# Pacing of the embedding-row gathers on the GpSimd queue with scratch fills

A Trainium2 kernel in raw Bass, reviewed for correctness before it was run.

## The reference

~~~python
import numpy as np
import jax
import jax.numpy as jnp
def _softmax(x, axis=-1):
    return jax.nn.softmax(x, axis=axis)
def _gelu(x):
    return jax.nn.gelu(x, approximate=True)
def _silu(x):
    return jax.nn.silu(x)
def _sigmoid(x):
    return jax.nn.sigmoid(x)
def _layernorm(x, axis=-1, eps=1e-05):
    m = jnp.mean(x, axis=axis, keepdims=True)
    v = jnp.var(x, axis=axis, keepdims=True)
    return (x - m) / jnp.sqrt(v + eps)
def _scatter_add(tgt, idx, src, axis=0):
    return tgt.at[idx].add(src)
def _segment_sum(src, seg, n):
    return jax.ops.segment_sum(src, seg, n)
kernel_name = 'mk_dlrm_tower_d1_rec_r8_dbd913'
def setup_inputs(seed: int=0):
    np.random.seed(seed)
    _w = jnp.asarray
    def _rec_inputs():
        import jax
        import jax.numpy as jnp
        _tk = jax.random.key(seed)
        ids = jnp.stack([jax.random.randint(jax.random.fold_in(_tk, 200 + f), (2048,), 0, v, jnp.int32) for f, v in enumerate([12500, 1250, 12500, 125000, 12500, 12500, 1000, 12500, 1000, 1250, 12500, 1000, 1000, 1000, 1000, 1250, 1250, 1250, 1250, 1250, 1250, 1000, 1000, 1250, 1000, 1000])], axis=1)
        tbl_0 = 0.05 * jax.random.normal(jax.random.fold_in(_tk, 500 + 0), (12500, 128), jnp.float32)
        tbl_1 = 0.05 * jax.random.normal(jax.random.fold_in(_tk, 500 + 1), (1250, 128), jnp.float32)
        tbl_2 = 0.05 * jax.random.normal(jax.random.fold_in(_tk, 500 + 2), (12500, 128), jnp.float32)
        tbl_3 = 0.05 * jax.random.normal(jax.random.fold_in(_tk, 500 + 3), (125000, 128), jnp.float32)
        tbl_4 = 0.05 * jax.random.normal(jax.random.fold_in(_tk, 500 + 4), (12500, 128), jnp.float32)
        tbl_5 = 0.05 * jax.random.normal(jax.random.fold_in(_tk, 500 + 5), (12500, 128), jnp.float32)
        tbl_6 = 0.05 * jax.random.normal(jax.random.fold_in(_tk, 500 + 6), (1000, 128), jnp.float32)
        tbl_7 = 0.05 * jax.random.normal(jax.random.fold_in(_tk, 500 + 7), (12500, 128), jnp.float32)
        tbl_8 = 0.05 * jax.random.normal(jax.random.fold_in(_tk, 500 + 8), (1000, 128), jnp.float32)
        tbl_9 = 0.05 * jax.random.normal(jax.random.fold_in(_tk, 500 + 9), (1250, 128), jnp.float32)
        tbl_10 = 0.05 * jax.random.normal(jax.random.fold_in(_tk, 500 + 10), (12500, 128), jnp.float32)
        tbl_11 = 0.05 * jax.random.normal(jax.random.fold_in(_tk, 500 + 11), (1000, 128), jnp.float32)
        tbl_12 = 0.05 * jax.random.normal(jax.random.fold_in(_tk, 500 + 12), (1000, 128), jnp.float32)
        tbl_13 = 0.05 * jax.random.normal(jax.random.fold_in(_tk, 500 + 13), (1000, 128), jnp.float32)
        tbl_14 = 0.05 * jax.random.normal(jax.random.fold_in(_tk, 500 + 14), (1000, 128), jnp.float32)
        tbl_15 = 0.05 * jax.random.normal(jax.random.fold_in(_tk, 500 + 15), (1250, 128), jnp.float32)
        tbl_16 = 0.05 * jax.random.normal(jax.random.fold_in(_tk, 500 + 16), (1250, 128), jnp.float32)
        tbl_17 = 0.05 * jax.random.normal(jax.random.fold_in(_tk, 500 + 17), (1250, 128), jnp.float32)
        tbl_18 = 0.05 * jax.random.normal(jax.random.fold_in(_tk, 500 + 18), (1250, 128), jnp.float32)
        tbl_19 = 0.05 * jax.random.normal(jax.random.fold_in(_tk, 500 + 19), (1250, 128), jnp.float32)
        tbl_20 = 0.05 * jax.random.normal(jax.random.fold_in(_tk, 500 + 20), (1250, 128), jnp.float32)
        tbl_21 = 0.05 * jax.random.normal(jax.random.fold_in(_tk, 500 + 21), (1000, 128), jnp.float32)
        tbl_22 = 0.05 * jax.random.normal(jax.random.fold_in(_tk, 500 + 22), (1000, 128), jnp.float32)
        tbl_23 = 0.05 * jax.random.normal(jax.random.fold_in(_tk, 500 + 23), (1250, 128), jnp.float32)
        tbl_24 = 0.05 * jax.random.normal(jax.random.fold_in(_tk, 500 + 24), (1000, 128), jnp.float32)
        tbl_25 = 0.05 * jax.random.normal(jax.random.fold_in(_tk, 500 + 25), (1000, 128), jnp.float32)
        _rk = jax.random.fold_in(_tk, 7)
        r_dense_x = -0.000514642 + 1.00011 * jax.random.normal(jax.random.fold_in(_rk, 101), (2048, 128), jnp.float32)
        W_top1 = 0.0456912 * jax.random.normal(jax.random.fold_in(_tk, 801), (479, 512), jnp.float32)
        W_top2 = 0.0441942 * jax.random.normal(jax.random.fold_in(_tk, 802), (512, 256), jnp.float32)
        W_top3 = 0.0625 * jax.random.normal(jax.random.fold_in(_tk, 803), (256, 1), jnp.float32)
        b_top1 = jnp.zeros((512,), jnp.float32)
        b_top2 = jnp.zeros((256,), jnp.float32)
        return (r_dense_x, ids, tbl_0, tbl_1, tbl_2, tbl_3, tbl_4, tbl_5, tbl_6, tbl_7, tbl_8, tbl_9, tbl_10, tbl_11, tbl_12, tbl_13, tbl_14, tbl_15, tbl_16, tbl_17, tbl_18, tbl_19, tbl_20, tbl_21, tbl_22, tbl_23, tbl_24, tbl_25, W_top1, b_top1, W_top2, b_top2, W_top3)
    r_dense_x, ids, tbl_0, tbl_1, tbl_2, tbl_3, tbl_4, tbl_5, tbl_6, tbl_7, tbl_8, tbl_9, tbl_10, tbl_11, tbl_12, tbl_13, tbl_14, tbl_15, tbl_16, tbl_17, tbl_18, tbl_19, tbl_20, tbl_21, tbl_22, tbl_23, tbl_24, tbl_25, W_top1, b_top1, W_top2, b_top2, W_top3 = _rec_inputs()
    def _L0_rec_setup():
        import jax, jax.numpy as jnp
        import numpy as np
        F = 26
        D = 128
        B = 2048
        _TRIU_I, _TRIU_J = np.triu_indices(F + 1, k=1)
        _TRIU_I = jnp.asarray(_TRIU_I)
        _TRIU_J = jnp.asarray(_TRIU_J)
        key = jax.random.key(seed)
        k1, k2 = jax.random.split(key)
        sparse_x = jax.random.normal(k1, (B, F, D), dtype=jnp.float32)
        dense_x = jax.random.normal(k2, (B, D), dtype=jnp.float32)
        return {'sparse_x': sparse_x, 'dense_x': dense_x}
    _L0_rec_all = _L0_rec_setup()
    _L0_rec_in = {k: v for k, v in _L0_rec_all.items() if k in ()}
    del _L0_rec_all
    return {'r_dense_x': r_dense_x, 'ids': ids, 'tbl_0': tbl_0, 'tbl_1': tbl_1, 'tbl_2': tbl_2, 'tbl_3': tbl_3, 'tbl_4': tbl_4, 'tbl_5': tbl_5, 'tbl_6': tbl_6, 'tbl_7': tbl_7, 'tbl_8': tbl_8, 'tbl_9': tbl_9, 'tbl_10': tbl_10, 'tbl_11': tbl_11, 'tbl_12': tbl_12, 'tbl_13': tbl_13, 'tbl_14': tbl_14, 'tbl_15': tbl_15, 'tbl_16': tbl_16, 'tbl_17': tbl_17, 'tbl_18': tbl_18, 'tbl_19': tbl_19, 'tbl_20': tbl_20, 'tbl_21': tbl_21, 'tbl_22': tbl_22, 'tbl_23': tbl_23, 'tbl_24': tbl_24, 'tbl_25': tbl_25, 'W_top1': W_top1, 'b_top1': b_top1, 'W_top2': W_top2, 'b_top2': b_top2, 'W_top3': W_top3}
def reference(r_dense_x, ids, tbl_0, tbl_1, tbl_2, tbl_3, tbl_4, tbl_5, tbl_6, tbl_7, tbl_8, tbl_9, tbl_10, tbl_11, tbl_12, tbl_13, tbl_14, tbl_15, tbl_16, tbl_17, tbl_18, tbl_19, tbl_20, tbl_21, tbl_22, tbl_23, tbl_24, tbl_25, W_top1, b_top1, W_top2, b_top2, W_top3):
    import jax
    import jax.numpy as jnp
    def _L0_rec_ref(sparse_x, dense_x):
        import jax, jax.numpy as jnp
        import numpy as np
        F = 26
        D = 128
        B = 2048
        _TRIU_I, _TRIU_J = np.triu_indices(F + 1, k=1)
        _TRIU_I = jnp.asarray(_TRIU_I)
        _TRIU_J = jnp.asarray(_TRIU_J)
        combined = jnp.concatenate([sparse_x, dense_x[:, None, :]], axis=1)
        interact = jnp.einsum('bfd,bgd->bfg', combined, combined)
        return interact[:, _TRIU_I, _TRIU_J]
    e = jnp.stack([tbl_0[ids[:, 0]], tbl_1[ids[:, 1]], tbl_2[ids[:, 2]], tbl_3[ids[:, 3]], tbl_4[ids[:, 4]], tbl_5[ids[:, 5]], tbl_6[ids[:, 6]], tbl_7[ids[:, 7]], tbl_8[ids[:, 8]], tbl_9[ids[:, 9]], tbl_10[ids[:, 10]], tbl_11[ids[:, 11]], tbl_12[ids[:, 12]], tbl_13[ids[:, 13]], tbl_14[ids[:, 14]], tbl_15[ids[:, 15]], tbl_16[ids[:, 16]], tbl_17[ids[:, 17]], tbl_18[ids[:, 18]], tbl_19[ids[:, 19]], tbl_20[ids[:, 20]], tbl_21[ids[:, 21]], tbl_22[ids[:, 22]], tbl_23[ids[:, 23]], tbl_24[ids[:, 24]], tbl_25[ids[:, 25]]], axis=1)
    z = _L0_rec_ref(e, r_dense_x)
    z = z.reshape(z.shape[0], -1)
    h = jnp.concatenate([z, r_dense_x], axis=1)
    h = jnp.maximum(h @ W_top1 + b_top1, 0.0)
    h = jnp.maximum(h @ W_top2 + b_top2, 0.0)
    y = h @ W_top3
    return y
_drawn_inputs = setup_inputs
def setup_inputs(seed=0):
    import zlib
    import numpy as np
    out = dict(_drawn_inputs(seed))
    spreads = {'b_top1': (0.0, 0.1), 'b_top2': (0.0, 0.1)}
    factors = {}
    for name, (base, spread) in spreads.items():
        noise = np.random.default_rng([zlib.crc32(name.encode()), seed]).standard_normal(out[name].shape)
        drawn = base * np.exp(spread * noise) if base else spread * noise
        out[name] = jnp.asarray(drawn.astype(out[name].dtype))
    for name, factor in factors.items():
        out[name] = (out[name] * factor).astype(out[name].dtype)
    return out
~~~

## The kernel before

This version passed the check below.

~~~python
from contextlib import ExitStack
import numpy as np
import concourse.bass as bass
from concourse import mybir
from concourse.alu_op_type import AluOpType as ALU
ACT = mybir.ActivationFunctionType
F32 = mybir.dt.float32
F32R = mybir.dt.float32r
I32 = mybir.dt.int32
P = 128
B = 2048
D = 128
F = 26
TILES = B // P
CT = 4
CS = CT * P
CHUNKS = TILES // CT
WT = 2
WINDOWS = CT // WT
Q = 32
QUADS = P // Q
ONE_HOT = [6, 8, 11, 12, 13, 14, 21, 22]
GATHERED = [f for f in range(F) if f not in ONE_HOT]
NO, NG = len(ONE_HOT), len(GATHERED)
ROWS = 1000
KT = 8
RP = ROWS // KT
DENSE = 26
ORDER = GATHERED + [DENSE] + ONE_HOT
NF = F + 1
GROUP = 4
GROUPS = [list(range(g, min(g + GROUP, NG))) for g in range(0, NG, GROUP)]
NGR = len(GROUPS)
GS = NF - 1
PK = (NF - 1) // 2
PAIRS = PK * NF
ZT = [(s, min(P, PAIRS - s)) for s in range(0, PAIRS, P)]
NZ = len(ZT)
H1, H2 = 512, 256
T1, T2 = H1 // P, H2 // P
MLP_USES = T1 + T2 + 1
RING = 8
UNITS = NO * KT
HALF = NO // 2
assert UNITS % RING == 0 and PAIRS == NF * (NF - 1) // 2
W0_USES = [("L", 0), ("L", 1), ("T", 0, 0), ("L", 2), ("T", 0, 1), ("L", 3), ("T", 0, 2), ("L", 4), ("T", 0, 3),
           ("L", 5), ("T", 0, 4), ("L", 6), ("T", 1, 0), ("L", 7), ("T", 1, 1), ("T", 1, 2), ("T", 1, 3), ("T", 1, 4)]
W1_USES = [("T", t, g) for t in range(WT, CT) for g in range(NGR)]
USES = W0_USES + W1_USES
NU = len(USES)
USE = {u: i for i, u in enumerate(USES)}
assert NU == NO + CT * NGR and NU % 2 == 0
def build(nc, t_, out):
    ctx = ExitStack()
    with ctx:
        def sb(name, shape, dt=F32):
            return ctx.enter_context(nc.sbuf_tensor(name, shape, dt))
        def pb(name, shape):
            return ctx.enter_context(nc.psum_tensor(name, shape, F32))
        def sem(name):
            return ctx.enter_context(nc.semaphore(name))
        gather_ids = sb("gather_ids", [P, TILES, NG], I32)
        rows = [sb(f"rows{t}", [P, NG, D]) for t in range(WT)]
        xt = sb("xt", [P, CS, NF])
        dense_x = sb("dense_x", [P, CS])
        ids = sb("ids", [P, NO, CS], I32)
        ids_from = ids[:, :, :].bitcast(F32)
        onehot = sb("onehot", [P, RING, CS], F32R)
        table = sb("table", [P, NO, 2, KT, D], F32R)
        first_i = sb("first_i", [P, 1], I32)
        first = sb("first", [P, 1])
        ident = sb("ident", [P, P])
        lower = sb("lower", [P, PK, PK])
        zs = sb("zs", [P, GS, Q])
        packed = [sb(f"packed{t}", [P, PK, NF]) for t in range(WT)]
        zt = sb("zt", [P, NZ + 1, CS])
        h1 = sb("h1", [P, T1, CS])
        h2 = zt
        w1 = sb("w1", [P, NZ + 1, H1])
        w2 = sb("w2", [P, T1, H2])
        cols = sb("cols", [P, T1 + T2 + T2])
        raw = [b[:, a:a + n, :].rearrange("p a s -> p (a s)").rearrange("p (k d) -> p k d", k=KT)
               for b, a, n in ((h1, 0, 2), (h1, 2, 2), (zt, 0, 2), (zt, 2, 2), (w1, 0, 2), (w1, 2, 2), (w2, 0, T1))]
        RAWS = len(raw)
        ps_tr = [pb(f"ps_tr{i}", [P, 512]) for i in range(2)]
        ps_gram = [pb(f"ps_gram{t}", [P, Q, Q]) for t in range(WT)]
        ps_mlp = pb("ps_mlp", [P, CS])
        ps_zt = pb("ps_zt", [P, CS])
        s_gids = sem("s_gids")
        s_ids = sem("s_ids")
        s_from = sem("s_from")
        s_densex = sem("s_densex")
        s_densez = sem("s_densez")
        s_rows = [[sem(f"s_rows{t}_{g}") for g in range(NGR)] for t in range(WT)]
        s_raw = [sem(f"s_raw{j}") for j in range(NO)]
        s_w = sem("s_w")
        s_cols = sem("s_cols")
        s_out = sem("s_out")
        s_ident = sem("s_ident")
        s_const = sem("s_const")
        s_first = sem("s_first")
        s_high = sem("s_high")
        s_low = sem("s_low")
        s_unit = sem("s_unit")
        s_unit_used = sem("s_unit_used")
        s_tr = sem("s_tr")
        s_evac = sem("s_evac")
        s_xdense = sem("s_xdense")
        s_gram = sem("s_gram")
        s_zero = sem("s_zero")
        s_zs = sem("s_zs")
        s_pack1 = sem("s_pack1")
        s_packed = sem("s_packed")
        s_ztps = sem("s_ztps")
        s_zt = sem("s_zt")
        s_mlp = sem("s_mlp")
        s_act = sem("s_act")
        s_carrier = {e: sem(f"s_carrier_{e}") for e in ("dve", "pool", "sp")}
        def later(c, t=0):
            return t > 0 or not isinstance(c, int) or c > 0
        def bank(what):
            return ps_tr[USE[what] % 2]
        def mlp_bank(n):
            return (ps_mlp, ps_zt)[n % 2]
        block = ctx.enter_context(nc.Block())
        @block.sync
        def _(sp):
            def load_ids(c):
                sp.dma_start(ids[:, :, :].rearrange("p a s -> p (a s)"),
                             t_["ids_onehot"][bass.ds(c, 1), :].to_broadcast([P, NO * CS])).then_inc(s_ids, 16)
            def load_dense_x(c):
                sp.dma_start(dense_x[:, :], t_["dense"][:, bass.ds(c * CS, CS)]).then_inc(s_densex, 16)
            def load_dense_z(c):
                sp.dma_start(zt[:, NZ, :], t_["dense"][:, bass.ds(c * CS, CS)]).then_inc(s_densez, 16)
            def send_y(c):
                sp.wait_ge(s_act, (c + 1) * MLP_USES)
                sp.sem_inc(s_carrier["sp"], 1)
                sp.dma_start(out.rearrange("(a n) o -> a (n o)", a=CHUNKS)[bass.ds(c, 1), :], h1[0:1, 0, :]
                             ).then_inc(s_out, 16)
            sp.dma_start(gather_ids[:, :, :], t_["ids_gather"].rearrange("p (t f) -> p t f", t=TILES)).then_inc(s_gids, 16)
            for j, f in enumerate(ONE_HOT):
                if j >= RAWS:
                    sp.wait_ge(s_low, j - RAWS + 1)
                sp.dma_start(raw[j % RAWS][0:RP, :, :], t_[f"tbl_{f}"].rearrange("(p k) d -> p k d", k=KT)
                             ).then_inc(s_raw[j], 16)
                if j == 0:
                    load_ids(0)
                    sp.dma_start(cols[:, :], t_["cols"]).then_inc(s_cols, 16)
                    load_dense_x(0)
            full = sum(n == P for _, n in ZT)
            sp.wait_ge(s_low, NO)
            sp.dma_start(w1[:, 0:full, :], t_["w1"][0:full * P, :].rearrange("(k p) n -> p k n", p=P)).then_inc(s_w, 16)
            sp.dma_start(w1[0:ZT[-1][1], full, :], t_["w1"][full * P:PAIRS, :]).then_inc(s_w, 16)
            sp.dma_start(w1[:, NZ, :], t_["w1"][PAIRS:PAIRS + D, :]).then_inc(s_w, 16)
            sp.dma_start(w2[:, :, :], t_["W_top2"].rearrange("(k p) n -> p k n", p=P)).then_inc(s_w, 16)
            load_dense_z(0)
            def ahead(c):
                sp.wait_ge(s_unit, (c + 1) * UNITS)
                sp.sem_inc(s_carrier["sp"], 1)
                load_ids(c + 1)
                sp.wait_ge(s_xdense, c + 1)
                sp.sem_inc(s_carrier["sp"], 1)
                load_dense_x(c + 1)
            def behind(c):
                sp.wait_ge(s_mlp, (c - 1) * MLP_USES + T1)
                sp.sem_inc(s_carrier["sp"], 1)
                load_dense_z(c)
                send_y(c - 1)
            ahead(0)
            with sp.Fori(1, CHUNKS - 1) as c:
                ahead(c)
                behind(c)
            behind(CHUNKS - 1)
            send_y(CHUNKS - 1)
            sp.wait_ge(s_out, 16 * CHUNKS)
        @block.gpsimd
        def _(pool):
            def gather(c, w):
                for t in range(w * WT, (w + 1) * WT):
                    for r, f in enumerate(GATHERED):
                        pool.indirect_dma_start(
                            rows[t % WT][:, r, :], None, t_[f"tbl_{f}"],
                            bass.IndirectOffsetOnAxis(ap=gather_ids[:, c * CT + t, r:r + 1], axis=0)
                        ).then_inc(s_rows[t % WT][r // GROUP], 16)
            pool.iota(first_i[:, :], pattern=[[0, 1]], base=0, channel_multiplier=-KT).then_inc(s_const, 1)
            pool.memset(ident[:, :], 0.0).then_inc(s_ident, 1)
            pool.memset(lower[:, :, :], 1.0).then_inc(s_const, 1)
            pool.wait_ge(s_ident, 1)
            pool.affine_select(out=ident[:, :], in_=ident[:, :], compare_op=ALU.not_equal, fill=1.0,
                               base=0, pattern=[[-1, P]], channel_multiplier=1).then_inc(s_ident, 1)
            pool.wait_ge(s_const, 2)
            pool.affine_select(out=lower[:, :, :], in_=lower[:, :, :], compare_op=ALU.is_gt, fill=0.0,
                               base=1, pattern=[[1, PK], [-1, PK]], channel_multiplier=0).then_inc(s_const, 1)
            pool.wait_ge(s_gids, 16)
            for c in range(CHUNKS):
                for w in range(WINDOWS):
                    if c + w > 0:
                        pool.wait_ge(s_tr, (c * WINDOWS + w) * WT * NGR)
                        pool.wait_ge(s_gram, (c * WINDOWS + w) * WT)
                        pool.sem_inc(s_carrier["pool"], 1)
                    gather(c, w)
        @block.vector
        def _(dve):
            def make_units(c, lo, hi):
                for u in range(lo, hi):
                    j, k = divmod(u, KT)
                    if later(c):
                        dve.wait_ge(s_unit_used, (c - 1) * UNITS + (UNITS + u - RING + 1))
                    elif u >= RING:
                        dve.wait_ge(s_unit_used, u - RING + 1)
                    nc.vector.tensor_scalar(onehot[0:RP, u % RING, :], ids_from[0:RP, j, :],
                                            float(k), None, ALU.is_equal).then_inc(s_unit, 1)
            def units_start(c):
                dve.wait_ge(s_from, (c + 1) * 2)
                make_units(c, 0, RING)
            def pack(c, t):
                dve.wait_ge(s_gram, c * CT + (t + 1))
                if later(c, t):
                    dve.wait_ge(s_packed, c * CT + t)
                    dve.sem_inc(s_carrier["dve"], 1)
                nc.vector.transpose(zs[:, :, :], ps_gram[t % WT][:, :, 0:GS].rearrange("p s g -> p g s")).then_inc(s_zs, 1)
                dve.wait_ge(s_zs, c * CT + (t + 1))
                if later(c) or t >= WT:
                    dve.wait_ge(s_ztps, c * CT + (t - WT + 1))
                nc.vector.tensor_copy(packed[t % WT][:, :, :], zs[:, GS - 1:GS - 1 - PK:-1, NF - 1::-1][:, :, 0:NF]
                                      ).then_inc(s_pack1, 1)
                dve.wait_ge(s_pack1, c * CT + (t + 1))
                dve.sem_inc(s_carrier["dve"], 1)
                nc.vector.copy_predicated(packed[t % WT][:, :, 0:PK], lower[:, :, :].bitcast(I32), zs[:, 0:PK, 0:PK]
                                          ).then_inc(s_packed, 1)
            for t in range(WT):
                nc.vector.memset(ps_gram[t][:, :, :], 0.0).then_inc(s_zero, 1)
            dve.wait_ge(s_const, 1)
            nc.vector.tensor_copy(first[:, :], first_i[:, :]).then_inc(s_first, 1)
            for j in range(NO):
                dve.wait_ge(s_high, j + 1)
                nc.vector.tensor_tensor(table[0:RP, j, 1, :, :], raw[j % RAWS][0:RP, :, :],
                                        table[0:RP, j, 0, :, :].bitcast(F32), ALU.subtract).then_inc(s_low, 1)
                if j == 0:
                    dve.wait_ge(s_from, 1)
                if j == HALF:
                    dve.wait_ge(s_from, 2)
                make_units(0, j * KT, (j + 1) * KT)
            dve.wait_ge(s_const, 3)
            def rest(c, more):
                for t in range(WT):
                    pack(c, t)
                if more:
                    units_start(c + 1)
                for t in range(WT, CT):
                    pack(c, t)
            rest(0, True)
            with dve.Fori(1, CHUNKS - 1) as c:
                make_units(c, RING, UNITS)
                rest(c, True)
            make_units(CHUNKS - 1, RING, UNITS)
            rest(CHUNKS - 1, False)
        @block.scalar
        def _(act):
            def high(j):
                act.wait_ge(s_raw[j], 16)
                nc.scalar.copy(table[0:RP, j, 0, :, :], raw[j % RAWS][0:RP, :, :]).then_inc(s_high, 1)
            def shift_ids(c, h):
                if h == 0:
                    act.wait_ge(s_ids, (c + 1) * 16)
                a = ids[0:RP, h * HALF:(h + 1) * HALF, :]
                nc.scalar.activation(a.bitcast(F32), a, ACT.Identity, bias=first[0:RP, :]).then_inc(s_from, 1)
            def evac_table(c, j):
                act.wait_ge(s_unit_used, c * UNITS + (j + 1) * KT)
                nc.scalar.copy(xt[:, :, NG + 1 + j], bank(("L", j))[:, :]).then_inc(s_evac, 1)
            def evac_dense(c):
                act.wait_ge(s_densex, (c + 1) * 16)
                nc.scalar.copy(xt[:, :, NG], dense_x[:, :]).then_inc(s_xdense, 1)
            def evac_group(c, t, g):
                act.wait_ge(s_tr, (c * CT + t) * NGR + (g + 1))
                n, a = len(GROUPS[g]), GROUPS[g][0]
                nc.scalar.copy(xt[:, t * P:(t + 1) * P, a:a + n].rearrange("p s f -> p f s"),
                               bank(("T", t, g))[:, 0:n * P].rearrange("p (f s) -> p f s", f=n)).then_inc(s_evac, 1)
            def evac_zt(c, t):
                act.wait_ge(s_ztps, c * CT + (t + 1))
                full = sum(n == P for _, n in ZT)
                nc.scalar.copy(zt[:, 0:full, t * P:(t + 1) * P],
                               ps_zt[:, 0:full * P].rearrange("p (k s) -> p k s", k=full))
                nc.scalar.copy(zt[0:ZT[-1][1], full, t * P:(t + 1) * P],
                               ps_zt[0:ZT[-1][1], full * P:(full + 1) * P]).then_inc(s_zt, 1)
            def relu1(c, j):
                act.wait_ge(s_mlp, c * MLP_USES + (j + 1))
                nc.scalar.activation(h1[:, j, :], mlp_bank(j)[:, :], ACT.Relu, bias=cols[:, j:j + 1]).then_inc(s_act, 1)
            def relu2(c, j):
                act.wait_ge(s_mlp, c * MLP_USES + (T1 + j + 1))
                nc.scalar.activation(h2[:, j, :], mlp_bank(T1 + j)[:, :], ACT.Relu, bias=cols[:, T1 + j:T1 + j + 1]
                                     ).then_inc(s_act, 1)
            def keep_y(c):
                act.wait_ge(s_mlp, (c + 1) * MLP_USES)
                nc.scalar.copy(h1[0:1, 0, :], mlp_bank(T1 + T2)[0:1, :]).then_inc(s_act, 1)
            def evac_use(c, u):
                if u[0] == "L":
                    evac_table(c, u[1])
                else:
                    evac_group(c, u[1], u[2])
            def window0(c):
                if later(c):
                    for t in range(WT, CT):
                        evac_zt(c - 1, t)
                    act.wait_ge(s_gram, c * CT)
                evac_dense(c)
                for u in W0_USES:
                    evac_use(c, u)
            def window1(c):
                if later(c):
                    for j in range(T1):
                        relu1(c - 1, j)
                        if j:
                            evac_group(c, WT, j - 1)
                    for j in range(T2):
                        relu2(c - 1, j)
                        evac_group(c, WT, T1 - 1 + j)
                    keep_y(c - 1)
                else:
                    for g in range(NGR):
                        evac_group(c, WT, g)
                for t in range(WT):
                    evac_zt(c, t)
                if later(c):
                    act.wait_ge(s_out, c * 16)
                for g in range(NGR):
                    evac_group(c, WT + 1, g)
            def next_ids(c):
                for h in range(2):
                    shift_ids(c + 1, h)
            high(0)
            act.wait_ge(s_first, 1)
            shift_ids(0, 0)
            high(1)
            high(2)
            shift_ids(0, 1)
            for j in range(3, NO):
                high(j)
            act.wait_ge(s_cols, 16)
            window0(0)
            next_ids(0)
            window1(0)
            with act.Fori(1, CHUNKS - 1) as c:
                window0(c)
                next_ids(c)
                window1(c)
            window0(CHUNKS - 1)
            window1(CHUNKS - 1)
            for t in range(WT, CT):
                evac_zt(CHUNKS - 1, t)
            for j in range(T1):
                relu1(CHUNKS - 1, j)
            for j in range(T2):
                relu2(CHUNKS - 1, j)
            keep_y(CHUNKS - 1)
        @block.tensor
        def _(pe):
            def bank_free(c, u):
                if later(c):
                    pe.wait_ge(s_evac, c * NU + (u - 1))
                elif u >= 2:
                    pe.wait_ge(s_evac, u - 1)
            def lookup(c, j):
                bank_free(c, USE["L", j])
                for k in range(KT):
                    pe.wait_ge(s_unit, c * UNITS + (j * KT + k + 1))
                    if not later(c) and k == 0:
                        pe.wait_ge(s_low, j + 1)
                    for part in range(2):
                        i = nc.tensor.matmul(bank(("L", j))[:, :], table[0:RP, j, part, k, :],
                                             onehot[0:RP, (j * KT + k) % RING, :],
                                             start=(k == 0 and part == 0), stop=(k == KT - 1 and part == 1))
                    i.then_inc(s_unit_used, 1)
            def turn(c, t, g):
                bank_free(c, USE["T", t, g])
                pe.wait_ge(s_rows[t % WT][g], (c * WINDOWS + (t // WT + 1)) * (16 * len(GROUPS[g])))
                for k, r in enumerate(GROUPS[g]):
                    i = nc.tensor.transpose(bank(("T", t, g))[:, k * P:(k + 1) * P], rows[t % WT][:, r, :], ident[:, :])
                i.then_inc(s_tr, 1)
            def gram(c, t):
                pe.wait_ge(s_evac, c * NU + (USE["T", t, NGR - 1] + 1))
                if t == 0:
                    pe.wait_ge(s_xdense, c + 1)
                if later(c) or t >= WT:
                    pe.wait_ge(s_zs, c * CT + (t - WT + 1))
                else:
                    pe.wait_ge(s_zero, WT)
                for s in range(Q):
                    for q in range(QUADS):
                        x = t * P + q * Q + s
                        i = nc.tensor.matmul(ps_gram[t % WT][q * Q:q * Q + GS, s, 0:GS], xt[:, x, 0:GS],
                                             xt[:, x, 1:NF], start=True, stop=True)
                i.then_inc(s_gram, 1)
            def turn_pairs(c, t):
                pe.wait_ge(s_packed, c * CT + (t + 1))
                if later(c, t):
                    pe.wait_ge(s_zt, c * CT + t)
                if t == 0 and later(c):
                    pe.wait_ge(s_act, c * MLP_USES)
                flat = packed[t % WT][:, :, :].rearrange("p k i -> p (k i)")
                for k, (a, n) in enumerate(ZT):
                    i = nc.tensor.transpose(ps_zt[0:n, k * P:(k + 1) * P], flat[:, a:a + n], ident[:, :])
                i.then_inc(s_ztps, 1)
            def mlp_bank_free(c, n):
                if n >= 2:
                    pe.wait_ge(s_act, c * MLP_USES + (n - 1))
            def layer1(c, j):
                if j == 0:
                    pe.wait_ge(s_zt, (c + 1) * CT)
                    pe.wait_ge(s_densez, (c + 1) * 16)
                mlp_bank_free(c, j)
                for k in range(NZ + 1):
                    n = ZT[k][1] if k < NZ else D
                    i = nc.tensor.matmul(mlp_bank(j)[:, :], w1[0:n, k, j * P:(j + 1) * P], zt[0:n, k, :],
                                         start=(k == 0), stop=(k == NZ))
                i.then_inc(s_mlp, 1)
            def layer2(c, j):
                pe.wait_ge(s_act, c * MLP_USES + T1)
                mlp_bank_free(c, T1 + j)
                for k in range(T1):
                    i = nc.tensor.matmul(mlp_bank(T1 + j)[:, :], w2[:, k, j * P:(j + 1) * P], h1[:, k, :],
                                         start=(k == 0), stop=(k == T1 - 1))
                i.then_inc(s_mlp, 1)
            def layer3(c):
                pe.wait_ge(s_act, c * MLP_USES + (T1 + T2))
                for k in range(T2):
                    i = nc.tensor.matmul(mlp_bank(T1 + T2)[0:1, :], cols[:, T1 + T2 + k:T1 + T2 + k + 1], h2[:, k, :],
                                         start=(k == 0), stop=(k == T2 - 1))
                i.then_inc(s_mlp, 1)
            def window0(c, before):
                if before is not None:
                    for t in range(WT, CT):
                        turn_pairs(before, t)
                for u in W0_USES:
                    if u[0] == "L":
                        lookup(c, u[1])
                    else:
                        turn(c, u[1], u[2])
                for t in range(WT):
                    gram(c, t)
            def window1(c, before):
                if before is not None:
                    for j in range(T1):
                        layer1(before, j)
                        if j:
                            turn(c, WT, j - 1)
                    for j in range(T2):
                        layer2(before, j)
                        turn(c, WT, T1 - 1 + j)
                    layer3(before)
                else:
                    for g in range(NGR):
                        turn(c, WT, g)
                for t in range(WT):
                    turn_pairs(c, t)
                for g in range(NGR):
                    turn(c, WT + 1, g)
                for t in range(WT, CT):
                    gram(c, t)
            pe.wait_ge(s_ident, 2)
            pe.wait_ge(s_cols, 16)
            window0(0, None)
            window1(0, None)
            pe.wait_ge(s_w, 16 * 4)
            with pe.Fori(1, CHUNKS) as c:
                window0(c, c - 1)
                window1(c, c - 1)
            for t in range(WT, CT):
                turn_pairs(CHUNKS - 1, t)
            for j in range(T1):
                layer1(CHUNKS - 1, j)
            for j in range(T2):
                layer2(CHUNKS - 1, j)
            layer3(CHUNKS - 1)
def pair_row(a, b):
    f, g = min(a, b), max(a, b)
    return f * NF - f * (f + 1) // 2 + (g - f - 1)
def kernel(**inputs):
    import concourse.bacc as bacc
    from concourse.bass_utils import run_bass_kernel_spmd
    nc = bacc.Bacc("TRN2", target_bir_lowering=False, num_devices=1)
    x = {name: np.ascontiguousarray(a) for name, a in inputs.items()}
    slots = [(i, k) if i < k else (NF - 1 - i, NF - k) for k in range(1, PK + 1) for i in range(NF)]
    perm = [pair_row(ORDER[f], ORDER[g]) for f, g in slots] + list(range(PAIRS, PAIRS + D))
    arrays = {name: x[name] for name in ["W_top2"] + [f"tbl_{f}" for f in range(F)]}
    arrays["w1"] = x["W_top1"][perm]
    arrays["dense"] = np.ascontiguousarray(x["r_dense_x"].T)
    arrays["cols"] = np.ascontiguousarray(np.concatenate(
        [x["b_top1"].reshape(T1, P), x["b_top2"].reshape(T2, P), x["W_top3"].reshape(T2, P)]).T)
    arrays["ids_gather"] = np.ascontiguousarray(
        x["ids"].reshape(TILES, P, F)[:, :, GATHERED].transpose(1, 0, 2)).reshape(P, TILES * NG)
    arrays["ids_onehot"] = np.ascontiguousarray(
        x["ids"].reshape(CHUNKS, CS, F)[:, :, ONE_HOT].transpose(0, 2, 1)).reshape(CHUNKS, NO * CS)
    t_ = {n: nc.dram_tensor(f"in_{n}", a.shape, mybir.dt.from_np(a.dtype), kind="ExternalInput").ap()
          for n, a in arrays.items()}
    out = nc.dram_tensor("out_y", (B, 1), F32, kind="ExternalOutput").ap()
    build(nc, t_, out)
    r = run_bass_kernel_spmd(nc, [{f"in_{n}": a for n, a in arrays.items()}], core_ids=[0])
    return r.results[0]["out_y"]
~~~

## The change

The GpSimd queue issues 288 indirect gathers back to back, and the change spaces them out. After each gather it runs `FILLS` = 8 memsets of a small scratch tile `pause`, so that descriptor work and gather traffic are spread over the chunk instead of arriving in bursts. The scratch tile holds no data that anything uses. The gathers, their semaphores and all the arithmetic stay as they were.

~~~diff
--- before.py
+++ after.py
@@ -39,8 +39,10 @@
 H1, H2 = 512, 256
 T1, T2 = H1 // P, H2 // P
 MLP_USES = T1 + T2 + 1
 RING = 8
+PAUSE = 128
+FILLS = 8
 UNITS = NO * KT
 HALF = NO // 2
 assert UNITS % RING == 0 and PAIRS == NF * (NF - 1) // 2
 W0_USES = [("L", 0), ("L", 1), ("T", 0, 0), ("L", 2), ("T", 0, 1), ("L", 3), ("T", 0, 2), ("L", 4), ("T", 0, 3),
@@ -78,8 +80,9 @@
         h2 = zt
         w1 = sb("w1", [P, NZ + 1, H1])
         w2 = sb("w2", [P, T1, H2])
         cols = sb("cols", [P, T1 + T2 + T2])
+        pause = sb("pause", [P, PAUSE])
         raw = [b[:, a:a + n, :].rearrange("p a s -> p (a s)").rearrange("p (k d) -> p k d", k=KT)
                for b, a, n in ((h1, 0, 2), (h1, 2, 2), (zt, 0, 2), (zt, 2, 2), (w1, 0, 2), (w1, 2, 2), (w2, 0, T1))]
         RAWS = len(raw)
         ps_tr = [pb(f"ps_tr{i}", [P, 512]) for i in range(2)]
@@ -107,8 +110,9 @@
         s_evac = sem("s_evac")
         s_xdense = sem("s_xdense")
         s_gram = sem("s_gram")
         s_zero = sem("s_zero")
+        s_pause = sem("s_pause")
         s_zs = sem("s_zs")
         s_pack1 = sem("s_pack1")
         s_packed = sem("s_packed")
         s_ztps = sem("s_ztps")
@@ -174,15 +178,19 @@
             send_y(CHUNKS - 1)
             sp.wait_ge(s_out, 16 * CHUNKS)
         @block.gpsimd
         def _(pool):
+            def rest_pool(n):
+                for _ in range(n):
+                    pool.memset(pause[:, :], 0.0).then_inc(s_pause, 1)
             def gather(c, w):
                 for t in range(w * WT, (w + 1) * WT):
                     for r, f in enumerate(GATHERED):
                         pool.indirect_dma_start(
                             rows[t % WT][:, r, :], None, t_[f"tbl_{f}"],
                             bass.IndirectOffsetOnAxis(ap=gather_ids[:, c * CT + t, r:r + 1], axis=0)
                         ).then_inc(s_rows[t % WT][r // GROUP], 16)
+                        rest_pool(FILLS)
             pool.iota(first_i[:, :], pattern=[[0, 1]], base=0, channel_multiplier=-KT).then_inc(s_const, 1)
             pool.memset(ident[:, :], 0.0).then_inc(s_ident, 1)
             pool.memset(lower[:, :, :], 1.0).then_inc(s_const, 1)
             pool.wait_ge(s_ident, 1)
~~~

## The check

The check is the build for the chip, then a run in the instruction-level simulator with its race detector on. The run must end, and the outputs must be finite and agree with the reference within bounds. The ways it can end:

A. it passes
B. a data race: two accesses to the same memory (SBUF, PSUM or DRAM) that nothing orders, a PSUM bank conflict among them
C. a semaphore race: a wait that different increments can meet, or an increment or clear that is not ordered with a wait and can change what the wait sees
D. deadlock or hang: instructions wait on each other for ever, whether the build finds the cycle, the simulator stops, or the run times out
E. NaN or inf turns up in an output or on the way
F. wrong values: finite, but they differ from the reference by more than the check allows
G. a read of memory that was never written or still holds another tile's data, or an access out of bounds
H. the build refuses the kernel: no space, an operand or instruction that the hardware rules do not allow, or a check of the builder such as low-precision accumulation
I. the chip stops the program with an error

## The review, before the run

**What is new.** The change adds one SBUF tensor, `pause` [128, 128] fp32, one semaphore, `s_pause`, and `rest_pool(FILLS)` after every `indirect_dma_start`. No other engine's stream is edited.

**SBUF space.** Bytes per partition:
- `gather_ids` 1152, `rows` 18432, `xt` 55296, `dense_x` 2048.
- `ids` 16384, `onehot` 16384, `table` 65536.
- `ident` 512, `lower` 676, `zs` 3328, `packed` 2808.
- `zt`, `h1` and `w1` 8192 each, `w2` 4096, `cols` 32, and 8 for `first_i` and `first`.

The sum is 211268, and 211780 with `pause`. The Trainium skill's SBUF page leaves about 208 KiB, or 212992, after the descriptor scratch. About 1.1 KiB remains even with small padding. This is tight but it fits.

**Semaphores.** The kernel declared 48 semaphores and now declares 49. `s_pause` reaches 16 tiles × 18 gathers × 8 = 2304. Nothing waits on it, so no wait can be met by the wrong increment. `s_carrier` is already a semaphore that is incremented and never awaited.

**Gather counts.** `s_rows[t][g]` still gains 16 per gather. `turn` waits for `(c * WINDOWS + (t // WT + 1)) * (16 * len(GROUPS[g]))`, which is one round per window. The fills do not touch these semaphores.

**Reuse of `rows`.** `pool.wait_ge(s_tr, (c * WINDOWS + w) * WT * NGR)` still precedes each window's gathers after the first window. For c=0, w=1 that is 10 increments, which are the ten `turn` calls of window 0. This is unchanged and safe.

**Deadlock.** The memsets wait on nothing. They only delay Pool, and everything downstream is gated by semaphores. The 2304 fills of 128 elements lengthen the run by hundreds of microseconds at most. DVE's use of the shared port can delay Pool but cannot block it for ever.

**Dtypes, reads, values.** An fp32 memset into SBUF on GpSimd is already used for `ident`. `pause` is never read, so no NaN or stale data can spread. The output arithmetic is identical.

**The doubtful place: `pause` itself.** `pool.memset(pause[:, :], 0.0).then_inc(s_pause, 1)` runs eight times in a row per gather. It always covers the same 512 bytes on all 128 partitions. No `pool.wait_ge(s_pause, ...)` stands between two fills.

Fill n+1 can therefore be issued before anything has observed fill n complete. The increment announces completion, but with no wait it orders nothing. The first pair, after the first gather of chunk 0, is already a write-after-write on the same bytes without a completion edge. The gather between groups of eight adds no edge either.

On silicon this is probably harmless, since each Q7 core writes its own 16 partitions and every value is zero. The Trainium skill's GPSIMD page does say that a semaphore gates only what waits on it and does not hold back the next Pool instruction. A detector that asks for a happens-before edge does not look at values.

The rest of the kernel suggests that same-engine order alone was not relied on:
- `pool.wait_ge(s_ident, 1)` separates a Pool memset from a Pool in-place select.
- `dve.wait_ge(s_pack1, ...)` separates two DVE instructions that write `packed`.
- `dve.wait_ge(s_packed, c * CT + t)` protects `zs` from a same-engine write after read, and it costs an extra carrier instruction.

The one unsynchronised same-engine overwrite elsewhere is PE accumulation into a bank, which may be a special case. `evac_zt` shows that in-order completion is accepted, since its first copy carries no increment. If that rule also covers write-after-write on Pool, the version passes. That is the main alternative.

**Closed.** PSUM banks are untouched, because Pool does not access PSUM. Shapes and indices are unchanged.

Chances: A 37, B 55, C 2, D 2, E 0, F 0, G 1, H 3, I 0.

Forecast: B.

## The result

The version failed with a data race.

~~~text
RaceCondition: Single-core race (core 0)
WRITE(pause) without proper synchronization with prior op WRITE(pause) which is Pool instruction #12, but this WRITE is only synchronized with Pool instructions through #8.
Prior Instruction I-149 :  PL Memset out=[dt.float32@pause_set:[[128, 128], [1, 128]]] mode=Const constant=0  update:S[s_pause]++1
Current Instruction I-150 :  PL Memset out=[dt.float32@pause_set:[[128, 128], [1, 128]]] mode=Const constant=0  update:S[s_pause]++1
~~~

## The repair

A later version passed the same check. Against the failing version:

~~~diff
--- before.py
+++ after.py
@@ -40,8 +40,8 @@
 T1, T2 = H1 // P, H2 // P
 MLP_USES = T1 + T2 + 1
 RING = 8
-PAUSE = 128
-FILLS = 8
+PAUSE = 256
+FILLS = 3
 UNITS = NO * KT
 HALF = NO // 2
 assert UNITS % RING == 0 and PAIRS == NF * (NF - 1) // 2
@@ -179,9 +179,13 @@
             sp.wait_ge(s_out, 16 * CHUNKS)
         @block.gpsimd
         def _(pool):
+            fills = [0]
             def rest_pool(n):
                 for _ in range(n):
+                    if fills[0]:
+                        pool.wait_ge(s_pause, fills[0])
                     pool.memset(pause[:, :], 0.0).then_inc(s_pause, 1)
+                    fills[0] += 1
             def gather(c, w):
                 for t in range(w * WT, (w + 1) * WT):
                     for r, f in enumerate(GATHERED):
@@ -207,6 +211,7 @@
                         pool.wait_ge(s_gram, (c * WINDOWS + w) * WT)
                         pool.sem_inc(s_carrier["pool"], 1)
                     gather(c, w)
+            pool.wait_ge(s_pause, fills[0])
         @block.vector
         def _(dve):
             def make_units(c, lo, hi):
~~~

## Which parts matter

Each of these was run through the same check:

- only the part of the repair at lines 43 to 44 (from `PAUSE = 128`) of the failing version: failed with a data race, as before
- only the part of the repair at lines 182 to 185 (from `def rest_pool(n):`) of the failing version: passed the check

## Why

**The fault.** `rest_pool` runs `pool.memset(pause[:, :], 0.0).then_inc(s_pause, 1)` in a Python loop, eight times after each `indirect_dma_start`. Every one of these memsets writes the whole of `pause`: 128 elements on all 128 partitions. No `pool.wait_ge(s_pause, ...)` stands anywhere in the failing version.

Each memset raises `s_pause` when it completes, but an increment orders nothing until something waits for it. Two neighbouring memsets are therefore a write after a write on the same bytes, with no wait between them that is tied to the first one's completion.

**The message.** The prior write is I-149 and the current write is I-150. Both are `PL Memset` on `pause_set:[[128, 128], [1, 128]]`, and both carry `update:S[s_pause]++1`. The prior one is Pool instruction #12, while the current one "is only synchronized with Pool instructions through #8". The detector thus does not take issue order on the Pool queue as ordering for this overwrite.

The tool does not say how it counts Pool instructions, for example whether waits are included. Which memset of which gather is #12, and which earlier line is #8, is therefore not settled.

**What removes it.** The part of the repair from `def rest_pool(n):` is enough, since it passed alone. It keeps `fills = [0]`, issues `pool.wait_ge(s_pause, fills[0])` before every memset except the first, and adds one to the count after each.

Only these memsets raise `s_pause`, by one each. When n have been issued, `s_pause >= n` can hold only after all n have completed. The Pool loop `for c in range(CHUNKS)` is a Python loop and is fully unrolled, so the plain Python count is the right constant at each site. With `FILLS = 8` the waits run from 1 to 2303 for 2304 memsets.

This is a cure in the detector's own terms. It adds a real completion edge between every two writes; it does not hide the writes or switch off a check.

**What does not matter here.** `PAUSE = 256` with `FILLS = 3` failed alone with a data race, as before. It changes the size and number of fills, but at least two still follow each gather without a wait. That part got as far as the race, so the larger scratch tile did not stop the build.

The final `pool.wait_ge(s_pause, fills[0])` after the gathers is not needed for this check, since the version without it passed. It only makes the Pool stream end after the last fill.

**Not settled.** No run shows whether separate scratch slices per fill would also pass. Nor does any run show what the fills, with or without waits, do to the run time or to the spacing of the gathers.

## On a chip

Probably only the checker objects: every fill writes zero, nothing in the code reads `pause`, and so no order of the writes can change a result. The Trainium skill's GPSIMD page says that consecutive Pool instructions are no barrier between the Q7 cores, but it also gives core k its own 16 partitions of every instruction, so two identical fills do not cross cores. No chip run is shown.

## The review in hindsight

The forecast was B, and the cause was named exactly. The deciding step was "No `pool.wait_ge(s_pause, ...)` stands between two fills", followed by the point that an increment without a wait orders nothing. The review then looked at how the passing kernel treats same-engine reuse, such as `pool.wait_ge(s_ident, 1)` and `dve.wait_ge(s_pack1, ...)`. It took those waits as a sign that queue order was not relied on there.

It kept 37 for a pass because `evac_zt` shows a same-engine completion being covered by a later instruction's increment. That case could have been set apart from the code. Its two copies write different parts of `zt`, and their consumer waits on `s_zt`. The fills overwrite the same bytes with no waiter at all, so `evac_zt` says little about a write after a write.

The review also placed the first unordered pair after the first gather of chunk 0. By the code that pair is unordered, but the message does not show that it is the pair reported.

## What to carry to other kernels

When filler or scratch instructions are added to a queue, check the scratch buffer like any other: look for a wait that puts the second write to the same bytes after the first one's completion. This check demanded one between two memsets on the Pool queue, even though nobody reads the data; it did not demand one between the matmuls that accumulate into one bank in `lookup`. A `then_inc` that no `wait_ge` consumes orders nothing. Changing the size and count of the fills did not help here, because successive fills still overwrote the same bytes without a wait between them.
